# A change to a kernel

A Trainium2 kernel in raw Bass. Each change is traced through the code before it is run; then its result is given, and at the end why.

## The inputs

From the reference program:

~~~python
kernel_name = 'mk_prb_d2_jaxref_r8_b1c2cc'
~~~

The reference program's inputs, by name, type and shape:

~~~text
L0_attn_x: float32 [8, 256, 256]
L0_attn_W: float32 [256, 256]
L0_attn_lam_logit: float32 [4]
L0_attn_eta: float32 [4]
L0_attn_gamma: float32 [256]
L0_attn_beta: float32 [256]
L0_ffn_Wg: float32 [8, 256, 256]
L0_ffn_Wu: float32 [8, 256, 256]
L0_ffn_Wd: float32 [8, 256, 256]
L0_ffn_Ga: float32 [2, 256, 64]
L0_ffn_Gb: float32 [2, 64, 256]
L0_ffn_Ua: float32 [2, 256, 64]
L0_ffn_Ub: float32 [2, 64, 256]
L0_ffn_Da: float32 [2, 256, 64]
L0_ffn_Db: float32 [2, 64, 256]
L0_ffn_Wr: float32 [256, 8]
L0_ffn_temperature: float32 [1]
L1_attn_Wr: float32 [256, 256]
L1_attn_Wk: float32 [256, 256]
L1_attn_Wv: float32 [256, 256]
L1_attn_Wo: float32 [256, 256]
L1_attn_decay: float32 [256]
L1_attn_gn_weight: float32 [256]
L1_attn_gn_bias: float32 [256]
L1_ffn_gate_w: float32 [8, 256]
L1_ffn_expert_w: float32 [8, 256, 256]
L1_ffn_expert_b: float32 [8, 256]
~~~

## The kernel

This version passes the check below. Parts that the changes do not touch are left out, as marked.

~~~python
import math
from contextlib import ExitStack
import numpy as np
import concourse.bass as bass
from concourse import mybir
from concourse.alu_op_type import AluOpType as ALU
F32 = mybir.dt.float32
F32R = mybir.dt.float32r
I32 = mybir.dt.int32
U32 = mybir.dt.uint32
ACT = mybir.ActivationFunctionType
AX = mybir.AxisListType
# ... lines 13 to 19 left out
GT = GB * TIME
TILES = GT // P
GROUPS = BATCH // GB
LAST = GROUPS - 1
SCAN_AT = (5, 5, 5, 5)
NORM_AT = (4, 5, 5, 5)
REGION = LAST * GT
PIECES = 2 * LAST * GT // P + E - 1
SPARE = PIECES * P
# ... lines 29 to 32 left out
WIDE_UNITS = range(4, 9)
SCANS = 4
# ... lines 35 to 50 left out
WHERE = {name: n for n, name in enumerate(NAMES)}
# ... lines 52 to 54 left out
CHUNKS = ((0, 1), (1, 2), (2, 4), (4, 5), (5, 8), (8, 10), (10, 13), (13, 17), (17, 21), (21, 25), (25, 28),
          (28, 32), (32, 36), (36, 37))
CHUNK_OF = {n: c for c, (first, end) in enumerate(CHUNKS) for n in range(first, end)}
# ... lines 58 to 64 left out
SMALL = 2 * KC * E + 2 * SCANS + 1 + 3 * KC
class Chain:
    def __init__(self, eng, sem):
        self.eng, self.sem, self.count = eng, sem, 0
# ... lines 69 to 72 left out
def build(nc, x, weights, lora_gu, lora_down, small, bias, gamma_row, beta_row, sorted_rows, returned, part, out):
    ctx = ExitStack()
    with ctx:
        def sb(name, shape, dt=F32):
            return ctx.enter_context(nc.sbuf_tensor(name, shape, dt))
        def sem(name):
            return ctx.enter_context(nc.semaphore(name))
# ... lines 80 to 92 left out
        lam = small_in[:, 2 * KC * E:2 * KC * E + 2 * SCANS].rearrange("p (a k) -> p a k", a=2)
        temp = small_in[:, 2 * KC * E + 2 * SCANS:2 * KC * E + 2 * SCANS + 1]
# ... lines 95 to 150 left out
        PAIRS_AT = [(tile_at, first) for first in (2, 4) for tile_at in (w_hi_at, w_lo_at)]
        PAIRS_AT = [(tile_at, f"gate{first + n}") for tile_at, first in PAIRS_AT for n in range(2)]
# ... lines 153 to 203 left out
        carrier = sb("carrier", [1, 1])
# ... lines 205 to 214 left out
        chunk_loaded = [sem(f"chunk_loaded{n}") for n in range(len(CHUNKS))]
        lora_gu_loaded = [sem(f"lora_gu_loaded{e}") for e in range(2)]
        lora_down_loaded = sem("lora_down_loaded")
        small_loaded = sem("small_loaded")
        warm_made = sem("warm_made")
        table_loaded = sem("table_loaded")
        x_shift_ready = sem("x_shift_ready")
        xn_act_ready = sem("xn_act_ready")
        beta_loaded = sem("beta_loaded")
        gamma_loaded = sem("gamma_loaded")
        bias_loaded = sem("bias_loaded")
        bias_made = sem("bias_made")
        routers_ready = sem("routers_ready")
        routed = sem("routed")
        x_loaded = [sem(f"x_loaded{h}") for h in range(2)]
        stored = sem("stored")
        const_made = sem("const_made")
# ... lines 232 to 237 stand in the diff
        vector_low_ready = sem("vector_low_ready")
        pool_low_ready = sem("pool_low_ready")
        chain_setup = sem("chain_setup")
        chain_front = sem("chain_front")
        chain_scan = sem("chain_scan")
        logit0_ps = sem("logit0_ps")
        logit0_ready = sem("logit0_ready")
        chain_back = sem("chain_back")
        xn_ready = sem("xn_ready")
        xT_ps = sem("xT_ps")
        xT_hi_ready = sem("xT_hi_ready")
        xT_lo_ready = sem("xT_lo_ready")
        z_ps = sem("z_ps")
        z_hi_ready = sem("z_hi_ready")
        z_lo_ready = sem("z_lo_ready")
        h_ps = sem("h_ps")
        beta_added = sem("beta_added")
# ... lines 255 to 311 left out
        unit_evicted = sem("unit_evicted")
# ... lines 313 to 323 left out
        def load_x(eng, g, half):
            source = x[bass.ds(g * GT + half * 2 * P, 2 * P), :]
            eng.dma_start(rows[g % 2][:, 2 * half:2 * half + 2, :], source.rearrange("(t p) d -> p t d", p=P))\
                .then_inc(x_loaded[half], 16)
# ... lines 328 to 341 left out
        def unit_banks(u):
            if u < WIDE_UNITS.start:
                return MT
            return (GU[2 + u % 2] if u in WIDE_UNITS else MT[u % 2]), DN[(u + 1) % 2]
# ... lines 346 to 355 left out
        def _(sp):
            def load_chunk(c):
                first, end = CHUNKS[c]
                sp.dma_start(w_raw[:, first:end, :], weights[:, first:end, :]).then_inc(chunk_loaded[c], 16)
            def load_gu(e):
                rows = slice(e * RANK, (e + 1) * RANK)
                sp.dma_start(gu_factors[rows, :, :], lora_gu[rows, :, :]).then_inc(lora_gu_loaded[e], 16)
            load_x(sp, 0, 0)
            for c in range(6):
                load_chunk(c)
            sp.dma_start(beta[:, :], beta_row[:, :].partition_broadcast(P)).then_inc(beta_loaded, 16)
            load_gu(0)
            load_chunk(6)
            load_gu(1)
            sp.dma_start(down_factors[:, :, :], lora_down[:, :, :]).then_inc(lora_down_loaded, 16)
            sp.wait_ge(bias_made, 1)
            for row in BIAS_ROWS:
# ... lines 373 to 382 stand in the diff
                sp.dma_start(empty, weighted[0][:, 0:1, :].broadcast_to([P, empty.shape[1], D + 1])).then_inc(cleared, 16)
            for g in range(2):
                sp.wait_ge(att_lo_ready, at(g, KC, KC))
                for half in range(2):
                    source = x[(g + 2) * GT + half * 2 * P:(g + 2) * GT + (half + 1) * 2 * P, :]
                    sp.dma_start(ln[:, 2 * half:2 * half + 2, :], source.rearrange("(t p) d -> p t d", p=P))\
                        .then_inc(norm_x_loaded[half], 16)
                for t in range(TILES):
                    sp.wait_ge(result_ready, at(g, TILES, t + 1))
                    sp.dma_start(part[g * GT + t * P:g * GT + (t + 1) * P, :], rows[g % 2][:, t, :])\
                        .then_inc(part_stored, 16)
                sp.wait_ge(part_stored, at(g, 16 * TILES, 16 * TILES))
                for half in range(2):
                    load_x(sp, g + 2, half)
            sp.wait_ge(table_ready, 1)
            _, at_row = nc.values_load_multi_w_load_instructions(
                rows_at[:, 0:PIECES], engines=[nc.sync.engine], min_val=0, max_val=E * REGION,
                skip_runtime_bounds_check_because="the table holds an expert's region and a block inside it")
            sp.wait_ge(scattered, at(LAST, 16 * 2 * TILES, 0))
            def load_unit(u):
                for i, n in enumerate(UNIT_TILES[u]):
                    sp.dma_start(stage[u % STAGES][:, i, :], sorted_rows[bass.ds(at_row[n], P), :])\
                        .then_inc(unit_loaded[u % STAGES], 16)
            for u in range(STAGES):
                sp.wait_ge(gu_ps, at(LAST, 4 * E, 8 if u < STAGES // 2 else 16))
                load_unit(u)
            sp.wait_ge(gu_ps, at(LAST, 4 * E, 24))
            for g in range(2):
                sp.dma_start(sums_of[g], part[g * GT:(g + 1) * GT, :].rearrange("(t p) d -> p t d", p=P))\
                    .then_inc(part_loaded, 16)
            for u in range(STAGES, UNITS):
                sp.wait_ge(unit_T_ps, u - STAGES + 1)
                sp.wait_ge(to_row_made, u - STAGES + 1)
                load_unit(u)
            for n in range(RINGS):
                sp.wait_ge(made_stored[n], stored_by(UNITS, n))
            for g in range(LAST):
                for j in range(2):
                    first = SPARE + j * REGION + g * GT
                    source = returned[first:first + GT, :]
                    sp.dma_start(fetched[g][j], source.rearrange("(t p) d -> p t d", p=P)).then_inc(fetched_rows[g], 16)
            for n in range(LAST * TILES):
                sp.wait_ge(summed, n // 2 + 1)
                sp.dma_start(out[n * P:(n + 1) * P, :], sums_of[n // TILES][:, n % TILES, :]).then_inc(stored, 16)
            sp.wait_ge(stored, 16 * TILES * GROUPS)
        @block.gpsimd
        def _(pool):
# ... lines 430 to 437 left out
            nc.gpsimd.affine_select(out=carry_gain[:, 0, :], in_=carry_gain[:, 0, :],
                                    compare_op=ALU.not_equal, fill=1.0, base=0, pattern=[[-1, TIME]],
                                    channel_multiplier=1).then_inc(const_made, 1)
            def add_beta(g):
                pool.wait_ge(xn_ready, at(g, 2, 2))
                pool.wait_ge(xn_act_ready, at(g, 2, 2))
                for half in range(2):
                    pool.wait_ge(x_loaded[half], at(g, 16, 16))
                for t in range(TILES):
                    last = nc.gpsimd.tensor_tensor(rows[g % 2][:, t, :], rows[g % 2][:, t, :], beta[:, :], ALU.add)
                last.then_inc(beta_added, 1)
            def split_low(first, end):
                for n in range(first, end):
                    pool.wait_ge(high_ready, n + 1)
                    flat = w_lo[:, n, :, :].rearrange("p k d -> p (k d)")
                    nc.gpsimd.tensor_tensor(flat, w_raw[:, n, :],
                                            w_hi[:, n, :, :].rearrange("p k d -> p (k d)").bitcast(F32),
# ... lines 455 to 461 stand in the diff
            pool.wait_ge(routed, 1)
            split_low(8, 14)
            pool.wait_ge(beta_loaded, 16)
            pool.wait_ge(down_added, at(0, 2 * E, 2 * FIRST_BETA))
            for t in range(TILES):
                ins = nc.gpsimd.tensor_tensor(rows[0][:, t, :], rows[0][:, t, :], beta[:, :], ALU.add)
            ins.then_inc(beta_added, 1)
            split_low(14, 20)
            pool.wait_ge(xn_ready, at(1, 2, 2))
            split_low(20, FIRST_MATS)
            pool.wait_ge(bias_loaded, 16 * 3)
            nc.gpsimd.tensor_copy(bias_w[:, :], bias_raw[0:BIAS_K, :]).then_inc(bias_made, 1)
            pool.wait_ge(bias_made, 2)
            row = BIAS_ROWS[1]
            nc.gpsimd.tensor_tensor(bias_w[row:row + E, :], bias_raw[row:row + E, :],
                                    bias_w[row:row + E, :].bitcast(F32), ALU.subtract).then_inc(bias_made, 1)
            pool.wait_ge(bias_made, 3)
# ... lines 479 to 526 left out
            def return_rows(u):
                tiles = UNIT_TILES[u]
                pool.wait_ge(to_row_made, u + 1)
                pool.wait_ge(unit_evicted, u + 1)
# ... lines 531 to 577 left out
        def _(pe):
# ... lines 579 to 584 left out
            def passes(out_ap, pairs, first=True, last=True):
                n = 0
                for a_hi, a_lo, b_hi, b_lo in pairs:
                    for a, b in ((a_hi, b_hi), (a_hi, b_lo), (a_lo, b_hi)):
                        ins = nc.tensor.matmul(out_ap, a, b, start=(first and n == 0),
# ... lines 590 to 599 left out
            def transpose_x(g):
                for k in range(KC):
                    for t in range(TILES):
                        if k == 0:
                            if t < 2:
                                pe.wait_ge(xn_ready, at(g, 2, t + 1))
# ... lines 606 to 618 left out
            def scan_input(g):
                need("mix")
                for b in range(GB):
                    for half in range(2):
                        cols = slice((2 * b + half) * P, (2 * b + half + 1) * P)
                        ins = passes(MT[b][:, half * D:(half + 1) * D],
# ... lines 625 to 661 left out
                                          w_at(w_lo, name, k, slice(c * P, (c + 1) * P)),
                                          xT_hi[:, k, :], xT_lo[:, k, :]) for k in range(KC)])\
                        .then_inc(gu_ps, 1)
            def down(g, e):
                need(f"down{ORDER[e]}")
                pe.wait_ge(mid_lo_ready, at(g, 2 * E, 2 * e + 2))
                for t in range(TILES):
                    if t % 2 == 0 and e:
                        pe.wait_ge(down_added, at(g, 2 * E, 2 * (e - 1) + t // 2 + 1))
                    if t % 2 == 0 and not e and g:
                        pe.wait_ge(v_used, at(g - 1, KC, t // 2 + 1))
                    cols = slice(t * P, (t + 1) * P)
                    ins = passes(DN[t // 2][:, (t % 2) * D:(t % 2 + 1) * D],
                                 [(mid_hi[:, e % 2, k, cols], mid_lo[:, e % 2, k, cols],
                                   w_at(w_hi, f"down{ORDER[e]}", k), w_at(w_lo, f"down{ORDER[e]}", k)) for k in range(KC)])
                    if t % 2:
                        ins.then_inc(down_ps, 1)
# ... lines 679 to 684 stand in the diff
                                                              yT_hi[:, k, cols], yT_lo[:, k, cols])
                                                             for k in range(KC)])
                    ins.then_inc(rkv_ps, 1)
            def transpose_y(g):
                for t in range(TILES):
                    pe.wait_ge(yn_ready, at(g, TILES, t + 1))
                    for k in range(KC):
                        ins = nc.tensor.transpose(MT[k][:, t * P:(t + 1) * P], ln[:, t, k * P:(k + 1) * P],
                                                  ident[:, :])
                        if t == TILES - 1:
                            ins.then_inc(yT_ps, 1)
            def logits(g):
                pe.wait_ge(yT_lo_ready, at(g, KC, KC))
                router(logit1_bank(g), 1, yT_hi, yT_lo, logit1_ps)
            def rank(g):
                pe.wait_ge(bias_made, 5)
                pe.wait_ge(chosen_step, at(g, TILES + 1, TILES + 1))
# ... lines 702 to 705 left out
            def unit_transpose(u):
                bank = unit_banks(u)[0]
                pe.wait_ge(unit_loaded[u % STAGES],
                           unit_loads(u))
                if u:
                    pe.wait_ge(unit_lo_ready, u if u < WIDE_UNITS.start else u - 1)
                for i in range(len(UNIT_TILES[u])):
                    for k in range(KC):
                        ins = nc.tensor.transpose(bank[:, (2 * k + i) * P:(2 * k + i + 1) * P],
                                                  stage[u % STAGES][:, i, k * P:(k + 1) * P], ident[:, :])
                ins.then_inc(unit_T_ps, 1)
            def unit_product(u, owners):
                bank = unit_banks(u)[1]
                pe.wait_ge(unit_lo_ready, u + 1)
                if u:
                    pe.wait_ge(unit_evicted, u if u < WIDE_UNITS.start else u - 1)
                if u in (WIDE_UNITS.stop, WIDE_UNITS.stop + 1):
                    pe.wait_ge(v_used, at(LAST, KC, u - WIDE_UNITS.stop + 1))
                for i, n in enumerate(UNIT_TILES[u]):
                    ins = passes(bank[:, i * D:(i + 1) * D],
                                 [(pieceT_hi[u % 2][:, k, i, :], pieceT_lo[u % 2][:, k, i, :],
                                   w_hi[:, bass.ds(owners[n], 1), k, :].rearrange("p a d -> p (a d)"),
                                   w_lo[:, bass.ds(owners[n], 1), k, :].rearrange("p a d -> p (a d)"))
                                  for k in range(KC)])
                ins.then_inc(unit_ps, 1)
# ... lines 731 to 739 left out
            def expert_pair(g, job):
                pair, t = job // TILES, job % TILES
                c = (job % 4) // 2
                if t == 0:
                    need(f"expert{2 * pair + 1}")
                bank = (GU + MT)[job % 6]
                if job == 1:
                    pe.wait_ge(logit1_read, at(g, 1, 1))
                if job < 4:
                    pe.wait_ge(k_used if job % 2 else r_ready, at(g, KC, c + 1))
                elif job > 5:
                    pe.wait_ge(y_added, job - 5)
                cols = slice(t * P, (t + 1) * P)
                first = WHERE[f"expert{2 * pair}"]
                passes(bank[:, :].rearrange("p (e d) -> p e d", e=2),
                       [(yT_hi[:, k, cols], yT_lo[:, k, cols],
                         w_hi[:, first:first + 2, k, :], w_lo[:, first:first + 2, k, :]) for k in range(KC)])\
# ... lines 757 to 763 left out
            def transpose_gates(g):
                pe.wait_ge(gates_ready, at(g, 1, 1))
                if g < LAST:
                    pe.wait_ge(place_ready, g + 1)
                for t in range(TILES):
                    ins = nc.tensor.transpose(late_banks(g)[0][0:BIAS_K, t * P:(t + 1) * P], gates_wide[:, t, :],
                                              ident[:, :])
                ins.then_inc(gatesT_ps, 1)
            def project_o(g):
# ... lines 773 to 776 left out
                for t in range(TILES):
# ... lines 778 to 780 left out
                    ins = passes(o, [(att_hi_of(g)[:, k, cols], att_lo_of(g)[:, k, cols], w_at(w_hi, "o", k),
                                      w_at(w_lo, "o", k)) for k in range(KC)], first=False)
# ... lines 783 to 792 left out
            router(M0, 0, xT_hi, xT_lo, logit0_ps)
            def unit(u, owners):
                unit_transpose(u)
                if u:
                    unit_product(u - 1, owners)
            def load_owners(first, end):
                pe.wait_ge(table_ready, 1)
                _, some = nc.values_load_multi_w_load_instructions(
                    owner_at[:, first:end], engines=[nc.tensor.engine], min_val=WHERE["expert0"],
                    max_val=WHERE["expert0"] + E - 1,
                    skip_runtime_bounds_check_because="the table holds the number of one of the experts")
                return list(some)
            def group(g, nxt):
                owners = []
                for e in range(1, E):
                    gate_up(g, e, [0])
                    if g == LAST and e == E - 1:
# ... lines 810 to 817 stand in the diff
                    if e == SCAN_AT[g] + 1:
                        scan(g)
                    if g == 0 and e == 2:
                        pe.wait_ge(logit0_ready, 1)
                        pe.wait_ge(lora_gu_loaded[0], 16)
                        for i in (0, 1):
                            lora(i)
                    if g == 0 and e == 3:
                        pe.wait_ge(lora_added, 2)
                        pe.wait_ge(lora_gu_loaded[1], 16)
                        for i in (2, 3):
                            lora(i)
                    if g == 0 and e == 4:
                        pe.wait_ge(lora_added, 4)
                        pe.wait_ge(lora_down_loaded, 16)
                        for i in (4, 5):
                            lora(i)
                    if e == 1:
                        pe.wait_ge(logit0_ready, at(g, 1, 1))
                    if g and e == 3:
# ... lines 838 to 843 stand in the diff
                        transpose_gates(g - 1)
                    if e == SCAN_AT[g]:
                        pe.wait_ge(lora_added, LORA)
                        if g:
                            pe.wait_ge(result_ready, at(g - 1, TILES, TILES))
                        scan_input(g)
                    if g == LAST and e == E - 1:
                        unit(2, owners)
                        unit(3, owners)
                    if e == E - 1 and nxt is not None:
                        pe.wait_ge(scan_normed, at(g, TILES, TILES))
                        transpose_x(nxt)
                down(g, E - 1)
                if nxt is not None:
                    pe.wait_ge(silu_ready, at(g, 2 * E, 2 * E))
                    pe.wait_ge(mid_ready, at(g, 2 * E, 2 * E))
                    pe.wait_ge(xT_lo_ready, at(nxt, KC, KC))
# ... lines 861 to 864 left out
                    gate_up(nxt, 0, [1])
                    logits(g)
                    pe.wait_ge(silu_ready, at(nxt, 2 * E, 2))
                    pe.wait_ge(mid_ready, at(nxt, 2 * E, 2))
                    pe.wait_ge(logit0_ready, at(nxt, 1, 1))
                    pe.wait_ge(down_added, at(g, 2 * E, 2 * E))
                    for c in range(KC):
                        project_rkv(g, c)
                    rank(g)
                else:
                    pe.wait_ge(silu_ready, at(g, 2 * E, 2 * E))
                    pe.wait_ge(mid_ready, at(g, 2 * E, 2 * E))
                    unit_transpose(4)
                    unit_product(3, owners)
                    owners += load_owners(24, PIECES)
                    unit_transpose(5)
                    pe.wait_ge(down_added, at(g, 2 * E, 2 * E))
# ... lines 882 to 896 stand in the diff
                    pe.wait_ge(k_used, at(g, KC, 1))
                    logits(g)
                    for u in range(11, UNITS):
                        unit(u, owners)
                    unit_product(UNITS - 1, owners)
                    for job in range(JOBS):
                        expert_pair(g, job)
                        if job == 2:
# ... lines 905 to 913 stand in the diff
        @block.scalar
# ... lines 915 to 922 stand in the diff
                else:
                    act.wait_ge(chunk_loaded[CHUNK_OF[n]], 16)
                copy(w_hi[:, n, :, :].rearrange("p k d -> p (k d)"), w_raw[:, n, :]).then_inc(high_ready, 1)
            def x_high(g):
                for k in range(KC):
                    act.wait_ge(xT_ps, at(g, KC, k + 1))
                    copy(xT_hi[:, k, :], MT[k][:, :]).then_inc(xT_hi_ready, 1)
            def z_high(g):
                for b in range(GB):
                    act.wait_ge(z_ps, at(g, GB, b + 1))
                    copy(z_hi[:, :, b, :], halves_of(MT[b])).then_inc(z_hi_ready, 1)
            def silu(g, e, c, mid_used=True):
                act.wait_ge(gu_ps, at(g, 4 * E, 4 * e + 2 * c + 1))
                if mid_used:
                    act.wait_ge(mid_lo_ready, at(g, 2 * E, 2 * (e - 1) + c + 1 if e else 0))
                nc.scalar.activation(mid[:, c, :], GU[2 * c][:, :], ACT.Silu).then_inc(silu_ready, 1)
            def mid_high(g, e, c):
# ... lines 940 to 1014 left out
            def unit_high(u):
                act.wait_ge(unit_T_ps, u + 1)
                if u >= 2:
                    act.wait_ge(unit_ps, u - 1)
                n = len(UNIT_TILES[u])
                copy(pieceT_hi[u % 2][:, :, 0:n, :],
                     unit_banks(u)[0][:, :].rearrange("p (k i s) -> p k i s", k=KC, i=2)[:, :, 0:n, :])\
                    .then_inc(unit_hi_ready, 1)
            def unit_out(u):
                act.wait_ge(unit_ps, u + 1)
                if u >= RINGS:
                    act.wait_ge(made_stored[u % RINGS], stored_by(u, u % RINGS))
                n = len(UNIT_TILES[u])
                copy(made[u % RINGS][:, 0:n, :], unit_banks(u)[1][:, 0:n * D].rearrange("p (i d) -> p i d", i=n))\
                    .then_inc(unit_evicted, 1)
            def unit(u):
                unit_high(u)
                if u:
                    unit_out(u - 1)
            def group(g, nxt):
                for e in range(1 if g else 2, E):
# ... lines 1036 to 1038 left out
                    if g == LAST and e == E - 1:
                        unit(0)
# ... lines 1041 to 1046 left out
                    if g == LAST and e == E - 1:
                        unit(1)
# ... lines 1049 to 1057 left out
                    if g == LAST and e == E - 1:
                        unit(2)
                        unit(3)
# ... lines 1061 to 1068 left out
                        for n in range(FIRST_MATS + 2 * (e - 4), FIRST_MATS + 2 * (e - 3)):
                            high(n)
                def y_high():
                    for k in range(KC):
                        act.wait_ge(yT_ps, at(g, KC, k + 1))
                        copy(yT_hi[:, k, :], MT[k][:, :]).then_inc(yT_hi_ready, 1)
                if nxt is not None:
                    x_high(nxt)
                    silu(nxt, 0, 0)
                    y_high()
                    mid_high(nxt, 0, 0)
                    route_start(nxt)
                    silu(nxt, 0, 1)
                    mid_high(nxt, 0, 1)
                    route_exp(nxt)
                    tanh_r_half(g, 0)
                    tanh_gap(g)
                    tanh_r_half(g, 1)
# ... lines 1087 to 1094 stand in the diff
                    unit_high(10)
                    unit_out(9)
                    unit(11)
                    tanh_r_half(g, 1)
                    for u in range(12, UNITS):
                        unit(u)
                    unit_out(UNITS - 1)
                    tanh_gap(g)
                    for c in range(KC):
                        att_norm(g, c)
                        att_high(g, c)
                    gates_out(g)
                    for t in range(TILES):
                        act.wait_ge(result_ready, at(g, TILES, t + 1))
                        act.dma_start(out[g * GT + t * P:g * GT + (t + 1) * P, :], rows[g % 2][:, t, :])\
                            .then_inc(stored, 16)
            for g in range(GROUPS):
                group(g, g + 1 if g < LAST else None)
        @block.vector
        def _(dve):
# ... lines 1115 to 1119 left out
            def carry_wait():
                v.memset(carrier[:, :], 0.0)
# ... lines 1122 to 1136 left out
            def norm_end(link, last_stats, stats, mv, rstd, tiles=WHOLE):
                link(last_stats)
                carry_wait()
# ... lines 1140 to 1154 left out
            def x_norm(g, last_stats):
# ... lines 1156 to 1160 left out
                for t in range(2):
                    v.tensor_scalar(ln[:, t, :], norm_source(g)[:, t, :], mv0[:, t, 0:1], rstd0[:, t:t + 1],
                                    ALU.subtract, ALU.mult).then_inc(xn_ready, 1)
# ... lines 1164 to 1177 left out
            def top_two(link, values, picked):
                carry_wait()
# ... lines 1180 to 1182 left out
                carry_wait()
# ... lines 1184 to 1353 left out
            def unit_low(u):
                dve.wait_ge(unit_hi_ready, u + 1)
                n = len(UNIT_TILES[u])
                if u >= 2:
                    dve.wait_ge(unit_ps, u - 1)
                low(pieceT_lo[u % 2][:, :, 0:n, :],
                    unit_banks(u)[0][:, :].rearrange("p (k i s) -> p k i s", k=KC, i=2)[:, :, 0:n, :],
                    pieceT_hi[u % 2][:, :, 0:n, :]).then_inc(unit_lo_ready, 1)
                find_returns(u)
# ... lines 1363 to 1399 left out
            def moments_start(g):
                carry_wait()
# ... lines 1402 to 1404 left out
            def moments_middle(g):
                dve.wait_ge(moments_ps, at(g, 2, 1))
                back(v.tensor_copy(mean_g[:, :], late_banks(g)[1][:, 0:GB]))
                back(v.tensor_tensor(spread_g[:, :], mv_g[:, :, 0], mean_g[:, :], ALU.subtract))
                back(v.tensor_tensor(spread_g[:, :], spread_g[:, :], spread_g[:, :], ALU.mult))
                v.tensor_tensor(spread_g[:, :], spread_g[:, :], mv_g[:, :, 1], ALU.add)\
                    .then_inc(moments_ready, 1)
            def moments_end(g):
                dve.wait_ge(moments_ps, at(g, 2, 2))
                rsqrt(back, rstd_g[:, :], late_banks(g)[1][:, 4:4 + GB], 4 * GN_EPS, GB)
                back(v.tensor_tensor(gain_g[:, :, :], norm_w.unsqueeze(2).broadcast_to([P, KC, GB]),
                                     rstd_g[:, :].unsqueeze(1).broadcast_to([P, KC, GB]), ALU.mult))
                back(v.tensor_tensor(shift_g[:, :, :], gain_g[:, :, :],
                                     mean_g[:, :].unsqueeze(1).broadcast_to([P, KC, GB]), ALU.mult))
                v.tensor_tensor(shift_g[:, :, :], norm_b.unsqueeze(2).broadcast_to([P, KC, GB]),
                                shift_g[:, :, :], ALU.subtract).then_inc(gain_ready, 1)
            def pair_add(g, job):
                pair, t = job // TILES, job % TILES
                dve.wait_ge(y_ps, job + 1)
                for i in range(2):
                    if i:
                        back(ins)
                    ins = v.scalar_tensor_tensor(rows[g % 2][:, t, :], (GU + MT)[job % 6][:, i * D:(i + 1) * D],
# ... lines 1428 to 1432 left out
                    dve.wait_ge(weighted_ready, at(g, 2 * TILES, 2 * TILES))
                else:
                    dve.wait_ge(y_added, JOBS)
                for t in range(TILES):
                    if t % 2 == 0:
                        dve.wait_ge(proj_ps, at(g, 2, t // 2 + 1))
                    v.tensor_tensor(rows[g % 2][:, t, :], rows[g % 2][:, t, :],
                                    late_banks(g)[t // 2][:, (t % 2) * D:(t % 2 + 1) * D], ALU.add)\
                        .then_inc(result_ready, 1)
            def make_scan_matrix(scans):
                if 0 in scans:
                    dve.wait_ge(lam_tanh, 1)
                    dve.wait_ge(const_made, 5)
                    setup(v.tensor_scalar(lam[:, 0, :], lam[:, 0, :], 0.5, 0.5, ALU.mult, ALU.add))
                unit, run = carry_gain[:, 0, :], carry_gain[:, 1, :]
                for k in scans:
                    setup(v.tensor_tensor_scan(run, lam[:, 0, k:k + 1].broadcast_to([P, TIME]), unit, 0.0,
# ... lines 1450 to 1456 stand in the diff
                if c == 0:
                    dve.wait_ge(toep_made, 1)
                    dve.wait_ge(decay_tanh, 1)
                    setup(v.tensor_scalar(decay, decay, 0.5, 0.5, ALU.mult, ALU.add))
                    setup(v.tensor_scalar(decay, decay, 1e-7, None, ALU.max))
                p = carry_gain[:, c, :]
                d = decay[:, c:c + 1].broadcast_to([P, TIME - 1])
                setup(v.memset(p[:, 0:1], 1.0))
                setup(v.tensor_tensor_scan(p[:, 1:TIME], d, d, 1.0, ALU.mult, ALU.min))
                setup(v.tensor_scalar(p, p, 1e10, 1.0, ALU.mult, ALU.min))
            def split_routers():
                dve.wait_ge(small_loaded, 16)
                setup(v.reciprocal(inv_temp[:, :], temp))
                hi, lo = [routers[:, :, :, part, :].rearrange("p n k e -> p (n k) e") for part in range(2)]
                setup(v.tensor_copy(hi, router_raw))
                low(lo, router_raw, hi).then_inc(routers_ready, 1)
            def add_lora(i):
                n = WHERE[LORA_NAMES[i]]
                dve.wait_ge(chunk_loaded[CHUNK_OF[n]], 16)
                dve.wait_ge(lora_ps, i + 1)
                v.tensor_tensor(w_raw[:, n, :], w_raw[:, n, :], LORA_PS[i][:, :], ALU.add).then_inc(lora_added, 1)
            def vector_low(n):
                dve.wait_ge(high_ready, n + 1)
                low(w_lo[:, n, :, :].rearrange("p k d -> p (k d)"), w_raw[:, n, :],
                    w_hi[:, n, :, :].rearrange("p k d -> p (k d)")).then_inc(vector_low_ready, 1)
            v.memset(xT_lo[:, 0, :].bitcast(F32), 0.0).then_inc(warm_made, 1)
# ... lines 1483 to 1496 stand in the diff
            mid_mul(0, 1, [0])
            route_middle(0)
            route_best(0)
            mid_mul(0, 1, [1])
            def group(g, nxt, first=False):
                for e in range(1, E):
                    late = g == LAST and e == E - 1
                    if not (first and e == 1):
                        mid_mul(g, e, [0])
                        if late:
                            unit_low(0)
                        if first and e in (3, 4, 5):
                            add_lora(2 * e - 6)
                            add_lora(2 * e - 5)
                        if first and e == NORM_AT[g]:
                            stats = x_stats(nxt)
                        if g and e == 2:
                            gates_end(g - 1)
                            weigh_rows(g - 1)
                            find_places(g - 1)
                        mid_mul(g, e, [1])
                        if late:
                            unit_low(1)
                    if g and e == 1:
                        route_end(g)
                    if g and e == 3:
                        moments_middle(g - 1)
                    mid_low(g, e)
                    if first and e == 1:
                        route_end(g)
                    if g and e == 3:
                        spread_gates(g - 1)
                    if e == SCAN_AT[g] + 1:
                        scan_stats(g)
                    if e == SCAN_AT[g] + 2:
# ... lines 1532 to 1537 stand in the diff
                        moments_start(g - 1)
                    if g and e == 3:
                        moments_end(g - 1)
                    if late:
                        unit_low(2)
                        unit_low(3)
                    if e == SCAN_AT[g]:
                        z_low(g)
                    if e == NORM_AT[g] and nxt is not None:
# ... lines 1547 to 1554 stand in the diff
                    y_norm(g, y_add(g, 1))
                    mid_mul(nxt, 0, [0])
                    y_low(g)
                    route_start(nxt)
                    mid_low(nxt, 0, [0])
                    mid_mul(nxt, 0, [1])
                    mid_low(nxt, 0, [1])
                    route_middle(nxt)
                    gates_start(g)
                    attention_start(g, 0)
                    attention_end(g, 0)
                    attention_start(g, 1)
                    route_best(nxt)
                else:
                    y_add(g, 0)
                    stats = y_add(g, 1)
                    unit_low(4)
                    unit_low(5)
                    norm_end(back, stats, stats1, mv1, rstd1)
# ... lines 1574 to 1581 stand in the diff
                    attention_half_end(g, 0)
                    attention_half_start(g, 1)
                    unit_low(10)
                    unit_low(11)
                    attention_half_scan(g, 1)
                    unit_low(12)
                    attention_half_end(g, 1)
                    for u in range(13, UNITS):
# ... lines 1590 to 1601 stand in the diff
def kernel(L0_attn_x, L0_attn_W, L0_attn_lam_logit, L0_attn_eta, L0_attn_gamma, L0_attn_beta, L0_ffn_Wg,
           L0_ffn_Wu, L0_ffn_Wd, L0_ffn_Ga, L0_ffn_Gb, L0_ffn_Ua, L0_ffn_Ub, L0_ffn_Da, L0_ffn_Db, L0_ffn_Wr,
           L0_ffn_temperature, L1_attn_Wr, L1_attn_Wk, L1_attn_Wv, L1_attn_Wo, L1_attn_decay,
           L1_attn_gn_weight, L1_attn_gn_bias, L1_ffn_gate_w, L1_ffn_expert_w, L1_ffn_expert_b):
    import concourse.bacc as bacc
    from concourse.bass_utils import run_bass_kernel_spmd
    a = np.asarray
    mats = {"mix": a(L0_attn_W).T, "r": a(L1_attn_Wr).T, "k": a(L1_attn_Wk).T, "v": a(L1_attn_Wv).T,
            "o": a(L1_attn_Wo).T}
    for e in range(E):
        mats[f"gate{e}"], mats[f"up{e}"], mats[f"down{e}"] = a(L0_ffn_Wg)[e], a(L0_ffn_Wu)[e], a(L0_ffn_Wd)[e]
        mats[f"expert{e}"] = a(L1_ffn_expert_w)[e]
    weights = np.ascontiguousarray(
        np.stack([mats[n] for n in NAMES]).reshape(MATS, KC, P, D).transpose(2, 0, 1, 3).reshape(P, MATS, KC * D))
    def factors(pairs):
        return np.stack([m for first, second in pairs for m in (a(first).T, a(second))], axis=1)
    lora_gu = np.concatenate([factors([(a(L0_ffn_Ga)[e], a(L0_ffn_Gb)[e]), (a(L0_ffn_Ua)[e], a(L0_ffn_Ub)[e])])
# ... lines 1619 to 1648 left out
~~~

## The check

Each version is built for the chip and then run in the instruction-level simulator with its race detector on. The run must end, and the outputs must be finite and agree with the reference within bounds. A version can fail by a data race, a semaphore race, a deadlock, NaN or inf, wrong values, a read of memory that it has not written, or a refusal by the build. The simulator fills memory that was never written with NaN and refuses most reads of bytes that still belong to an earlier tile.

## Change 1, to the kernel above

~~~diff
--- before.py
+++ after.py
@@ -232,6 +232,7 @@
         lam_tanh = sem("lam_tanh")
         decay_tanh = sem("decay_tanh")
         toep_made = sem("toep_made")
+        powers_made = sem("powers_made")
         lora_ps = sem("lora_ps")
         lora_added = sem("lora_added")
         high_ready = sem("high_ready")
@@ -373,10 +374,10 @@
                 sp.dma_start(bias_raw[row:row + E, :], bias[:, :]).then_inc(bias_loaded, 16)
             for c in range(7, len(CHUNKS)):
                 load_chunk(c)
+            for half in range(2):
+                load_x(sp, 1, half)
             sp.wait_ge(toep_made, 1)
             sp.dma_start(gamma[:, :], gamma_row[:, :].partition_broadcast(P)).then_inc(gamma_loaded, 16)
-            for half in range(2):
-                load_x(sp, 1, half)
             sp.wait_ge(zero_made, 1)
             for e in range(E + 1):
                 empty = sorted_rows[e * REGION:min((e + 1) * REGION, E * REGION + P), :].rearrange("(n p) d -> p n d", p=P)
@@ -455,7 +456,7 @@
                                             ALU.subtract).then_inc(pool_low_ready, 1)
             pool.wait_ge(xn_act_ready, 2)
             split_low(2, 4)
-            pool.wait_ge(toep_made, 1)
+            pool.wait_ge(powers_made, 1)
             split_low(4, 7)
             pool.wait_ge(mid_ready, at(0, 2 * E, 2 * 1 + 2))
             split_low(7, 8)
@@ -679,6 +680,8 @@
             def project_rkv_half(g, h):
                 cols = half_cols(h)
                 for name, bank in (("r", GU[2 * h]), ("k", GU[2 * h + 1]), ("v", DN[h])):
+                    if name == "v":
+                        pe.wait_ge(unit_evicted, WIDE_UNITS.stop - 1 + h)
                     for c in range(KC):
                         ins = passes(bank[:, half_cols(c)], [(w_at(w_hi, name, k, slice(c * P, (c + 1) * P)),
                                                               w_at(w_lo, name, k, slice(c * P, (c + 1) * P)),
@@ -810,8 +813,8 @@
                         need(f"expert{E - 1}")
                         pe.wait_ge(scan_normed, at(g, TILES, TILES))
                         unit(0, owners)
-                    if g == LAST and e in (5, 6, 7):
-                        owners += load_owners(8 * (e - 5), 8 * (e - 4))
+                    if g == LAST and e in (6, 7):
+                        owners += load_owners(16 * (e - 6), 16 * (e - 6) + 8)
                     gate_up(g, e, [1])
                     if g == LAST and e == E - 1:
                         unit(1, owners)
@@ -838,6 +841,8 @@
                         moments(g - 1, 0)
                     if g and e == 5:
                         project_o(g - 1)
+                    if g == LAST and e == 6:
+                        owners += load_owners(8, 16)
                     down(g, e - 1)
                     if g and e == 3:
                         moments(g - 1, 1)
@@ -882,15 +887,13 @@
                     unit_product(4, owners)
                     unit(6, owners)
                     unit(7, owners)
+                    unit_transpose(8)
                     transpose_y(g)
                     unit_product(7, owners)
-                    unit_transpose(8)
+                    unit_product(8, owners)
                     pe.wait_ge(yT_lo_ready, at(g, KC, KC))
-                    unit_product(8, owners)
-                    pe.wait_ge(unit_evicted, 8)
                     project_rkv_half(g, 0)
                     unit_transpose(9)
-                    pe.wait_ge(unit_evicted, 9)
                     project_rkv_half(g, 1)
                     unit_transpose(10)
                     unit_product(9, owners)
@@ -905,9 +908,9 @@
                             pe.wait_ge(unit_evicted, UNITS)
                             moments(g, 0)
                         if job == 4:
+                            transpose_gates(g)
+                        if job == 6:
                             moments(g, 1)
-                        if job == 6:
-                            transpose_gates(g)
                     project_o(g)
             for g in range(GROUPS):
                 group(g, g + 1 if g < LAST else None)
@@ -915,8 +918,8 @@
         def _(act):
             def copy(o, i):
                 return nc.scalar.activation(o, i, ACT.Copy)
+            load_x(act, 0, 1)
             act.dma_start(small_in[:, :], small[:, :]).then_inc(small_loaded, 16)
-            load_x(act, 0, 1)
             def high(n):
                 if NAMES[n] in LORA_NAMES:
                     act.wait_ge(lora_added, LORA_NAMES.index(NAMES[n]) + 1)
@@ -1087,8 +1090,9 @@
                 else:
                     for u in range(4, 8):
                         unit(u)
+                    unit_high(8)
                     y_high()
-                    unit(8)
+                    unit_out(7)
                     unit_out(8)
                     tanh_r_half(g, 0)
                     unit_high(9)
@@ -1450,7 +1454,10 @@
                                                ALU.mult, ALU.add))
                     setup(v.scalar_tensor_tensor(gamma[:, :], run, lam[:, 1, k:k + 1],
                                                  gamma[:, :] if k else unit, ALU.mult, ALU.add))
-                if SCANS - 1 in scans:
+                if SCANS - 1 not in scans:
+                    carry_wait()
+                    v.memset(carrier[:, :], 0.0).then_inc(powers_made, 1)
+                else:
                     setup(v.tensor_copy(toep_hi[:, :], gamma[:, :]))
                     low(toep_lo[:, :], gamma[:, :], toep_hi[:, :]).then_inc(toep_made, 1)
             def make_carry_gain(c):
@@ -1483,14 +1490,13 @@
             v.memset(weighted[0][:, 0, :], 0.0).then_inc(zero_made, 1)
             dve.wait_ge(const_made, 3)
             setup(v.tensor_scalar(base[:, :], expert_id[:, :], float(REGION), None, ALU.mult))
-            split_routers()
             x_norm(0, x_stats(0))
             vector_low(0)
+            split_routers()
             x_low(0)
             vector_low(1)
             make_scan_matrix((0, 1))
             mid_mul(0, 0, [0])
-            make_scan_matrix((2, 3))
             mid_mul(0, 0, [1])
             mid_low(0, 0)
             route_start(0, M0)
@@ -1532,6 +1538,8 @@
                         dve.wait_ge(scan_added, at(g, TILES, TILES))
                     if g and e == 5:
                         result(g - 1)
+                    if first and e == 3:
+                        make_scan_matrix((2, 3))
                     down_add(g, e - 1)
                     if g and e == 2:
                         attention_end(g - 1, 1)
@@ -1547,8 +1555,8 @@
                         x_norm(nxt, stats if first else x_stats(nxt))
                     if g == LAST and e == 4:
                         make_table()
-                    if first and e in (2, 5):
-                        make_carry_gain(e // 3)
+                    if first and e in (5, 6):
+                        make_carry_gain(e - 5)
                 if nxt is not None:
                     x_low(nxt)
                     y_add(g, 0)
@@ -1574,8 +1582,8 @@
                     unit_low(6)
                     y_out(g)
                     unit_low(7)
+                    unit_low(8)
                     y_low(g)
-                    unit_low(8)
                     attention_half_start(g, 0)
                     attention_half_scan(g, 0)
                     unit_low(9)
@@ -1590,12 +1598,14 @@
                         unit_low(u)
                     moments_start(g)
                     gates_start(g)
-                    moments_middle(g)
                     gates_end(g)
-                    moments_end(g)
                     spread_gates(g)
                     for job in range(JOBS):
                         pair_add(g, job)
+                        if job == 1:
+                            moments_middle(g)
+                        if job == 4:
+                            moments_end(g)
                     result(g)
             for g in range(GROUPS):
                 group(g, g + 1 if g < LAST else None, first=g == 0)
~~~

### Trace

1. Hunks in diff order.
   - New semaphore `powers_made`.
   - SP: `load_x(sp, 1, half)` moves above `sp.wait_ge(toep_made, 1)`. It touches `rows[1]` and `x_loaded[0..1]`.
   - Pool: the wait before `split_low(4, 7)` changes from `toep_made` to `powers_made`.
   - PE `project_rkv_half`: a `unit_evicted` wait before "v", on DN[h].
   - PE `load_owners`: pieces 0–8 and 16–24 before `gate_up`, 8–16 before `down`.
   - PE tail: `unit_transpose(8)` before `transpose_y`; two eviction waits removed. Banks GU, MT and DN.
   - PE jobs: `transpose_gates` after job 4, `moments(g, 1)` after job 6.
   - ACT: `load_x(act, 0, 1)` ahead of `small`; `unit_high(8)` before `y_high`.
   - DVE: `powers_made` increment; `split_routers` after `vector_low(0)`; scan powers 2 and 3 at e=3 of group 0; carry gains at e=5, 6; `unit_low(8)` before `y_low`; moments moved between pair adds.

2. `powers_made`. `make_scan_matrix((0, 1))` does not contain scan 3, so it runs `v.memset(carrier[:, :], 0.0).then_inc(powers_made, 1)` once. The later call takes the `else` branch and raises `toep_made`. Pool waits for 1 and there is one increment. The name is declared. A [1,1] fp32 memset into SBUF is legal on the Vector engine.

3. Scan matrix lifetime. `run` and `unit` are `carry_gain[:, 1]` and `carry_gain[:, 0]`, and partial sums sit in `gamma`. Could something overwrite them between the two calls? `make_carry_gain(0)` now runs at e=5 and `make_carry_gain(1)` at e=6, both after e=3; formerly e=2 would have fallen inside the gap. The first also waits `toep_made`. The SP load of `gamma` still follows `sp.wait_ge(toep_made, 1)`. `toep_hi` is first needed by the scan at e=6, after e=3 on the Vector queue. No overwrite appears.

4. `small` and routers. The `small` DMA is only second on ACT, and `split_routers` keeps `dve.wait_ge(small_loaded, 16)`. The scan matrix reads `lam` after `lam_tanh`. PE's router needs x transposes that come from `x_norm`, and `split_routers` precedes `x_low(0)`, so no circular wait appears.

5. Moved x loads. `load_x(sp, 0, 0)` raises `x_loaded[0]` by 16, and `load_x(act, 0, 1)` raises `x_loaded[1]` by 16. `load_x(sp, 1, 0)` and `load_x(sp, 1, 1)` raise the same two semaphores again. The consumer form for group g is `x_loaded[half], at(g, 16, 16)`: 16 for group 0, 32 for group 1. What holds group 1's loads back until group 0's have arrived?

6. Before the change, SP stood at `sp.wait_ge(toep_made, 1)`. The Vector engine raised that after `x_norm(0, x_stats(0))`, hence after consuming group 0's rows and their semaphores. That was the fence. After the change the SP stream up to group 1's loads is: `load_x(sp, 0, 0)`, six chunks, beta, factors, `sp.wait_ge(bias_made, 1)`, bias rows, chunks 7 to 13, then `load_x(sp, 1, half)`. `load_chunk` and `load_gu` contain only `dma_start`.

7. Does `bias_made` ≥ 1 imply x has landed? The printed increments on Pool come after `pool.wait_ge(bias_loaded, 16 * 3)`, and those bias loads are issued after this very wait. So the first increment is an earlier one in left-out lines; `pool.wait_ge(bias_made, 2)` after the copy confirms one earlier increment. Its line is not printed, and no printed line ties it to `x_loaded`.

8. Does queue order close it? For half 1 the first load is on ACT's queue and the second on SP's, with no wait between. For half 0 both are on SP, but the Trainium skill's DMA page says completion is not FIFO per issuing engine. It also says that two DMAs in flight sharing one semaphore can satisfy a wait before the earlier one has fully landed, since each engine posts its own part of the 16. So `x_loaded[1]` ≥ 16 can be met wholly or partly by group 1's load, while `rows[0]` tiles 2 and 3 are still arriving. Group 0's statistics would then read unlanded bytes. The destinations `rows[0]` and `rows[1]` are distinct, so the writes do not collide; the ambiguous count is the fault.

9. PE tail. `unit_transpose(8)` writes GU[2] after `unit_lo_ready` ≥ 7, so unit 6 (also GU[2]) has been read. `transpose_y` writes MT, which wide units 4–8 do not use. `unit_product(7)` writes DN[0] after `unit_evicted` ≥ 6 (unit 5); `unit_product(8)` writes DN[1] after 7 (unit 6). `project_rkv_half(0)` "v" waits 9-1+0=8, unit 7 out of DN[0]; half 1 waits 9, unit 8 out of DN[1]. Its r and k banks GU[2], GU[3] were read by the time product 8 passed `unit_lo_ready` ≥ 9. The removed waits are replaced.

10. Deadlock over that tail. ACT runs high(8), `y_high`, out(7), out(8); DVE runs low(6), `y_out`, low(7), low(8), `y_low`. low(8) needs high(8), which needs transpose 8, which needs low(6). `unit_high(8)` also needs `unit_ps` ≥ 7, product 6, issued in `unit(7)`. Every edge points backwards.

11. Owners. e=6 appends 0–8, then 8–16 before `down`, and e=7 appends 16–24; 24 onward is appended later. List order is preserved, and `unit(0)` comes after all three in e=7.

12. Jobs. `moments_middle` after pair 1 needs PE's `moments(g, 0)` after job 2, which waits on no later pair. `moments(g, 1)` after job 6 needs `moments_ready`, raised after pair 1. `moments_end` after pair 4 needs that PE step. Job 6 needs only `y_added` 1. No cycle shows; the bodies of `gates_end` and `spread_gates` are left out.

13. Ranking: the only finding is the unfenced reuse of `x_loaded`, certain in the printed ordering and met at group 0's first wait. Data damage would depend on timing, while the ambiguous semaphore is present on every schedule. The forecast is a semaphore race, unless a left-out line orders `bias_made` behind the x loads.

Verdict before the run: it fails with a semaphore race (chance of passing: 27 in 100).

### Result

The version failed with a semaphore race.

~~~text
SemaphoreRace: SP (I-102) increments semaphore 128:x_loaded0 from 16 to 32 and is not ordered after DVE (I-5364)'s wait for it >= 16, which can be met by SP (I-79) (incremented it to 16) and also by this update: on hardware the wait may pass after either.
~~~

## Trying a fix

Steps 5 to 8 found this: I-102 is SP's group 1 load, I-79 its group 0 load, and I-5364 the Vector wait for `x_loaded0` at 16. Before group 1's loads, SP must know both first counts complete; `x_loaded[1]` has the same slip.

~~~diff
--- before.py
+++ after.py
@@ -376,4 +376,5 @@
                 load_chunk(c)
             for half in range(2):
+                sp.wait_ge(x_loaded[half], 16)
                 load_x(sp, 1, half)
             sp.wait_ge(toep_made, 1)
~~~

Each second increment now follows the increments that every wait for 16 counts, whichever engine waits, and the loads still stand ahead of the `toep_made` wait. The group 0 loads wait on nothing issued later, so no cycle forms. What remains is a fault hidden behind this one: an earlier use of `rows[1]`, or the moved scan matrix and tail steps, whose bodies are partly left out. Chance of passing: 80 in 100.

The patched version failed with a data race.

~~~text
RaceCondition: Single-core race (core 0)
WRITE(carrier) without proper synchronization with prior op WRITE(carrier) which is DVE instruction #37, but this WRITE is only synchronized with DVE instructions through #36.
Prior Instruction I-5426 : DVE Memset wait:S[chain_setup]>=8 out=[dt.float32@carrier_set:[[1, 1], [1, 1]]] mode=Const constant=0 
Current Instruction I-5427 : DVE Memset out=[dt.float32@carrier_set:[[1, 1], [1, 1]]] mode=Const constant=0  update:S[powers_made]++1
~~~

### A second try, on top of the first

The run shows the first fault gone: no race on `x_loaded0` is reported, and a fault it hid now shows. I-5426 is the memset inside `carry_wait()`, and it takes the pending wait for `chain_setup` at 8. I-5427 is the change's own memset of the same `carrier`, which raises `powers_made`. It has no wait, so it is ordered only through instruction #36, while I-5426 is #37. The change set this off by writing `carrier` twice in a row. A repair has to leave no unsynchronized second write. Without the `carry_wait()` call the change's memset takes the `chain_setup` wait itself, the place where I-5426 stood without complaint, and still raises `powers_made` after both scans. No other printed place has two such memsets back to back.

~~~diff
--- before.py
+++ after.py
@@ -1457,5 +1457,4 @@
                                                  gamma[:, :] if k else unit, ALU.mult, ALU.add))
                 if SCANS - 1 not in scans:
-                    carry_wait()
                     v.memset(carrier[:, :], 0.0).then_inc(powers_made, 1)
                 else:
~~~

One memset now carries both the wait and the increment, so the reported pair no longer exists, and `powers_made` still reaches 1 for Pool. Later `carrier` writes likely stay behind chain waits that cover this one. The open risk is another hidden ordering: `gates_end(g)` and `spread_gates(g)` lost the chained moments steps between them in the last group, and their bodies are left out. Chance of passing: 73 in 100.

The patched version passed the check.

The patched version passed in the simulator; it was not run on a chip. `sp.wait_ge(x_loaded[half], 16)` cures the semaphore race, and the dropped `carry_wait()` leaves one write. The first try's "SP must know both first counts complete" is too strong: order after each consumer's wait would also do. The second rested on the left-out `Chain` body. Each half of group 1's x loads now waits for the same half of group 0's; no change hunk was tested alone.

## Why change 1 failed

The first fault falls under this rule: an increment that a `>=` wait did not count is safe when it is ordered after that wait, or after the increments that the wait counted. Here it was ordered after neither. In the kernel before the change `sp.wait_ge(toep_made, 1)` gave the order, since `make_scan_matrix((2, 3))` followed `x_norm(0, x_stats(0))` on the vector queue.

The second fault was hidden behind the first. For the race detector, two Vector writes of the same bytes need a wait or an explicit drain between them; their order in the queue is not enough. Before the change, `make_scan_matrix` held no memset of `carrier`. Both memsets store 0.0 in the same element, so their order could not change its value: the second patch removes a pair that the check refuses, not one shown to give a wrong result.

The Trainium skill's DMA page gives the reason on a chip: with two DMAs in flight on one semaphore, early engine completions of the second can fill the count before the first has landed. A chip could thus read unlanded rows; not run. `x_loaded1` likely had the same flaw, but the message names only `x_loaded0`.

The trace in hindsight. The forecast of a semaphore race was right. Steps 5 to 8 decided it.

Step 13 is false at "the only finding is the unfenced reuse of `x_loaded`" if it is read as the only fault. Step 2 found the memset of `carrier` legal and did not compare it with the `carry_wait()` just above it, and the first try's run stopped there.

Step 11 is false at "`unit(0)` comes after all three in e=7": `unit(0, owners)` stands before the `load_owners` call in that trip, so only pieces 0–16 are loaded. It is harmless, since `unit(0)` makes no product.

Step 6 is false at "six chunks": `load_chunk(6)` also precedes the `bias_made` wait, so there are seven.

Step 7 rested on the left-out first increment of `bias_made`; the message settles that it gives no order. Step 12 rested on the left-out bodies of `gates_end` and `spread_gates`; the patched version keeps those edits, so the simulator met neither a deadlock nor a race there.

To carry over. When a DMA load is moved above a wait and reuses a semaphore that an earlier load also raises, check that some remaining wait orders it after the consumer's wait for the earlier count, or after the earlier load's full count; sharing a queue with the earlier load does not.
